# A change to a kernel

A Trainium2 kernel in raw Bass. Each change is traced through the code before it is run; then its result is given, and at the end why.

## The inputs

From the reference program:

~~~python
kernel_name = 'mk_recurrent_d1_jaxref_r4_507147'
_drawn_inputs = setup_inputs
def setup_inputs(seed: int=0):
    np.random.seed(seed)
    _w = jnp.asarray
    def _L0_attn_setup():
        import jax, jax.numpy as jnp
        import numpy as np
        import math
        NUM_RFS = 256
        DIM = 256
        OUT_DIM = 256
        B, S = (4, 512)
        def _rfs(xw, ab, AB, gs):
            dot_products = jnp.einsum('...d,rd->...r', xw, ab[:, None] * gs)
            correction = (0.5 * jnp.sum(xw * xw, axis=-1))[..., None] * (ab * ab)
            return 1.0 / math.sqrt(NUM_RFS) * AB * jnp.exp(dot_products - correction)
        key = jax.random.key(seed)
        k1, k2, k3, k4 = jax.random.split(key, 4)
        x = jax.random.normal(k1, (B, S, DIM), dtype=jnp.float32) * 0.03
        input_weights = jax.random.normal(k2, (OUT_DIM, DIM), dtype=jnp.float32) * 0.03
        xis = jax.random.uniform(k3, (NUM_RFS,), dtype=jnp.float32) * 0.5
        proj_matrix = jax.random.normal(k4, (NUM_RFS, DIM), dtype=jnp.float32)
        return {'x': x, 'input_weights': input_weights, 'xis': xis, 'proj_matrix': proj_matrix}
    _L0_attn_in = _L0_attn_setup()
    def _L0_ffn_setup():
        import jax, jax.numpy as jnp
        import numpy as np
        D_IN, D_HID = (256, 1024)
        def _ternary(key, shape):
            return jax.random.randint(key, shape, -1, 2).astype(jnp.float32)
        def _tlin(x, w, s):
            return jnp.einsum('bsi,oi->bso', x, w) * s
        key = jax.random.key(seed)
        ks = jax.random.split(key, 12)
        inv = lambda fan: 1.0 / np.sqrt(fan).astype(np.float32)
        return {'x': jax.random.normal(ks[0], (4, 512, D_IN), dtype=jnp.float32), 'w1_w': _ternary(ks[1], (D_HID, D_IN)), 'w1_s': jax.random.uniform(ks[2], (D_HID,), dtype=jnp.float32) * inv(D_IN), 'w2_w': _ternary(ks[3], (D_HID, D_IN)), 'w2_s': jax.random.uniform(ks[4], (D_HID,), dtype=jnp.float32) * inv(D_IN), 'h1_w': _ternary(ks[5], (D_HID, D_HID)), 'h1_s': jax.random.uniform(ks[6], (D_HID,), dtype=jnp.float32) * inv(D_HID), 'h2_w': _ternary(ks[7], (D_HID, D_HID)), 'h2_s': jax.random.uniform(ks[8], (D_HID,), dtype=jnp.float32) * inv(D_HID), 'w3_w': _ternary(ks[9], (D_IN, D_HID)), 'w3_s': jax.random.uniform(ks[10], (D_IN,), dtype=jnp.float32) * inv(D_HID)}
    _L0_ffn_in = _L0_ffn_setup()
    _d = {'L0_attn_x': _L0_attn_in['x'], 'L0_attn_input_weights': _L0_attn_in['input_weights'], 'L0_attn_xis': _L0_attn_in['xis'], 'L0_attn_proj_matrix': _L0_attn_in['proj_matrix'], 'L0_ffn_w1_w': _L0_ffn_in['w1_w'], 'L0_ffn_w1_s': _L0_ffn_in['w1_s'], 'L0_ffn_w2_w': _L0_ffn_in['w2_w'], 'L0_ffn_w2_s': _L0_ffn_in['w2_s'], 'L0_ffn_h1_w': _L0_ffn_in['h1_w'], 'L0_ffn_h1_s': _L0_ffn_in['h1_s'], 'L0_ffn_h2_w': _L0_ffn_in['h2_w'], 'L0_ffn_h2_s': _L0_ffn_in['h2_s'], 'L0_ffn_w3_w': _L0_ffn_in['w3_w'], 'L0_ffn_w3_s': _L0_ffn_in['w3_s']}
    _x0 = _d['L0_attn_x']
    _d['L0_attn_x'] = jax.random.normal(jax.random.fold_in(jax.random.key(seed), 1), (8, 1024, 256), dtype=_x0.dtype)
    del _x0
    return _d
def setup_inputs(seed=0):
    import zlib
    import numpy as np
    out = dict(_drawn_inputs(seed))
    spreads = {}
    factors = {}
    for name, (base, spread) in spreads.items():
        noise = np.random.default_rng([zlib.crc32(name.encode()), seed]).standard_normal(out[name].shape)
        drawn = base * np.exp(spread * noise) if base else spread * noise
        out[name] = jnp.asarray(drawn.astype(out[name].dtype))
    for name, factor in factors.items():
        out[name] = (out[name] * factor).astype(out[name].dtype)
    return out
~~~

## The kernel

This version passes the check below. Parts that the changes do not touch are left out, as marked.

~~~python
from contextlib import ExitStack
import concourse.bass as bass
from concourse import mybir
P = 128
D = 256
H = 1024
R = 256
T = 512
NB = T // P
KD = D // P
KH = H // P
RSQRT_SEED = float(0x5F3759DF)
ALU = mybir.AluOpType
ACT = mybir.ActivationFunctionType
F32 = mybir.dt.float32
F32R = mybir.dt.float32r
I32 = mybir.dt.int32
FF, DOT, H1, H2, USES = "gated", "features", "hidden 1", "hidden 2", 26
FIRST = {FF: 0, H1: 8, DOT: 16, H2: 18}
LATER = {FF: 0, DOT: 8, H1: 10, H2: 18}
NSTAGE = 3
PAIRS = [(2, 3), (6, 7), (0, 1)]
BANK_DOT = (6, 7)
BANK_XT = (6, 7)
# ... lines 25 to 38 stand in the diff
    out += [("h1", k) for k in range(KH)] + [("h2", k) for k in range(KH)]
    out += [("w3", k) for k in range(0, KH, 4)]
    return out
def build(nc, x, win, proj, cols_in, w3s_in, wT, out):
    NT = x.shape[0] // T
    chunks = layer_chunks()
    n_of = {name: sum(c[0] == name for c in chunks) for name in ("w1", "w2", "h1", "h2", "w3")}
    cover = [n_of["w1"] + n_of["w2"], n_of["h1"], n_of["h2"] + n_of["w3"]]
    upto = [cover[0], cover[0] + cover[1], sum(cover)]
    with ExitStack() as ctx:
        def sb(name, shape, dt=F32):
            return ctx.enter_context(nc.sbuf_tensor(name, shape, dt))
        def sem(name):
            return ctx.enter_context(nc.semaphore(name))
        W = {
            "w1": sb("w1", [P, KD, H], F32R), "w2": sb("w2", [P, KD, H], F32R),
            "h1": sb("h1", [P, KH, H], F32R), "h2": sb("h2", [P, KH, H], F32R),
            "w3": sb("w3", [P, KH, D], F32R),
        }
        PT = sb("PT", [P, 2, KD, R], F32R)
        WS = sb("WS", [P, 2, KD, D], F32R)
        with nc.sbuf_tensor("land", [P, KH, 1024], F32) as land:
            pass
        bufB = sb("bufB", [P, KH, 2, T], F32R)
        A = [sb("bufA", [P, KH, 2, T], F32R), bufB]
        xT = sb("xT", [P, KD, 2, T], F32R)
        F = sb("F", [P, KD, 2, T], F32R)
        qrow = sb("qrow", [P, T])
        stage = sb("stage", [P, NSTAGE, T])
        xin = sb("xin", [P, NB, D])
        res = sb("res", [P, NB, D])
        yt = sb("yt", [P, 2, T])
        WF = sb("WF", [P, KD, D])
        qw = sb("qw", [P, D])
        piece = sb("piece", [P, 2, 256])
        lo = sb("lo", [P, 2, 256], F32R)
        QB = sb("QB", [P, NB, P])
        cols = sb("cols", [P, 34])
        w3s = sb("w3s", [P, D])
        ident = sb("ident", [P, P])
        ones = sb("ones", [P, 1])
        ck = sb("ck", [P, 32])
        ckr = sb("ckr", [P, 3])
        flags = sb("flags", [1, 3], I32)
        st = sb("st", [P, NB, 6])
        mv = sb("mv", [P, NB, 2])
        sm = sb("sm", [P, 4, NB])
        ss = sb("ss", [P, NB])
        ssw = sb("ssw", [P, KD])
        ab2 = sb("ab2", [P, KD])
        amp = sb("amp", [P, 3, KD])
        ps = ctx.enter_context(nc.psum_tensor("ps", [P, 8, T], F32))
        s_par = sem("s_par")
        s_pj = sem("s_pj")
        s_w3s = sem("s_w3s")
        s_wi = sem("s_wi")
        s_x = sem("s_x")
        s_res = sem("s_res")
        s_out = sem("s_out")
        g_cst = sem("g_cst")
        p_pw = sem("p_pw")
        p_qw = sem("p_qw")
        p_fl = sem("p_fl")
        p_dw = sem("p_dw")
        p_xT = sem("p_xT")
        p_q = sem("p_q")
        p_st = sem("p_st")
        p_y = sem("p_y")
        p_s = sem("p_s")
        a_ck = sem("a_ck")
        a_ab = sem("a_ab")
        a_pj = sem("a_pj")
# ... lines 111 to 116 stand in the diff
        v_ck = sem("v_ck")
        v_qw = sem("v_qw")
        v_pt = sem("v_pt")
        v_dw = sem("v_dw")
        v_wt = sem("v_wt")
        v_ckr = sem("v_ckr")
        v_fl = sem("v_fl")
        v_xn = sem("v_xn")
        v_qb = sem("v_qb")
        v_qr = sem("v_qr")
        v_xT = sem("v_xT")
        v_b = sem("v_b")
        v_e = sem("v_e")
        v_st = sem("v_st")
        v_y = sem("v_y")
        v_o = sem("v_o")
        lay = ("ff", "h1", "h2", "w3")
        g_raw = {n: [sem(f"g_raw_{n}{i}") for i in range(2)] for n in lay}
        g_lo = {n: sem("g_lo_" + n) for n in lay}
        p_us = {n: sem("p_us_" + n) for n in lay}
        def scale_col(layer, m):
            return cols[:, 8 * layer + m:8 * layer + m + 1]
        xis = cols[:, 32:34]
        def buf(t, layer):
            return A[(3 * t + layer) % 2]
        NS = KH + 2
        flat = [v[:, :, :].rearrange("p a b -> p (a b)") for v in (res, yt)]
        slots = [land[:, k, :] for k in range(KH)] + flat
        s_ck = [sem(f"s_ck{i}") for i in range(NS)]
        slot_of = [0, 1, 2, 3, 4, 5, 6, 7, 0, 1, 2, 3, 4, 5, 6, 7, 4, 5, 6, 7, 8, 9]
        assert len(slot_of) == len(chunks)
        def landed(i):
            return s_ck[slot_of[i]], 16 * slot_of[:i + 1].count(slot_of[i])
        def in_slot_before(i):
            return max((j for j in range(i) if slot_of[j] == slot_of[i]), default=None)
        pj = slots[8].rearrange("p (a b) -> p a b", a=4)[:, 0:2, :]
        wi = slots[9].rearrange("p (a b) -> p a b", a=4)[:, 0:2, :]
        QBw = slots[9][:, 2 * D:3 * D].rearrange("p (a b) -> p a b", a=2)
# ... lines 155 to 160 stand in the diff
            if name == "w3":
                return W[name][:, k:k + 4, :].rearrange("p a b -> p (a b)")
            return W[name][:, k, :]
        @block.sync
        def _(sp):
            sp.dma_start(xin[:, :, :], x_t[0]).then_inc(s_x, 16)
            sp.dma_start(cols[:, :], cols_in).then_inc(s_par, 16)
            sp.dma_start(pj[:, :, :], proj.rearrange("(a p) d -> p a d", p=P)).then_inc(s_pj, 16)
            sp.dma_start(wi[:, :, :], win.rearrange("(a p) d -> p a d", p=P)).then_inc(s_wi, 16)
            def load_x(t):
                sp.wait_ge(p_xT, t)
                sp.wait_ge(a_sq, NB * t)
                sp.dma_start(xin[:, :, :], x_t[t]).then_inc(s_x, 16)
            for i, (name, k) in enumerate(chunks):
                if slot_of[i] == 8:
                    sp.wait_ge(p_qw, 1)
                    sp.wait_ge(a_sqw, 2)
                if in_slot_before(i) is not None:
                    sp.wait_ge(v_ck, in_slot_before(i) + 1)
                n = 4 if name == "w3" else 1
                sp.dma_start(slots[slot_of[i]].rearrange("p (a b) -> p a b", a=n),
                             w_kpm[name][:, k:k + n, :]).then_inc(landed(i)[0], 16)
                if i + 1 == upto[0]:
                    sp.dma_start(w3s[:, :], w3s_in).then_inc(s_w3s, 16)
                if i + 1 == upto[1] and NT > 1:
                    load_x(1)
            sp.wait_ge(v_ck, len(chunks))
            def store(t):
                for j in range(2):
                    sp.wait_ge(v_o, 2 * t + j + 1)
                    sp.dma_start(o_t[t][:, 2 * j:2 * j + 2, :], res[:, 2 * j:2 * j + 2, :]).then_inc(s_out, 16)
            for t in range(NT):
                if t:
                    store(t - 1)
                    sp.wait_ge(s_out, 32 * t)
                sp.dma_start(res[:, :, :], x_t[t]).then_inc(s_res, 16)
                if t + 2 < NT:
                    load_x(t + 2)
            store(NT - 1)
            sp.wait_ge(s_out, 32 * NT)
        @block.gpsimd
        def _(pool):
            pool.memset(ident[:, :], 0.0).then_inc(g_cst, 1)
            pool.memset(ones[:, :], 1.0).then_inc(g_cst, 1)
            pool.wait_ge(g_cst, 2)
            pool.affine_select(out=ident[:, :], in_=ident[:, :], compare_op=ALU.not_equal, fill=1.0,
                               base=0, pattern=[[-1, P]], channel_multiplier=1).then_inc(g_cst, 1)
            def stream(name, t, pieces):
# ... lines 209 to 216 left out
                for c, (_, rounded) in enumerate(pieces):
# ... lines 218 to 224 left out
                    dst = lo[:, c % 2, :].rearrange("p (a b) -> p a b", a=a)
                    pool.tensor_tensor(dst, slot, rounded.bitcast(F32), ALU.subtract).then_inc(g_lo[name], 1)
            def pieces_of(name, m):
                blk = slice(m * P, (m + 1) * P)
                return [(w_kpm[name][:, k:k + 2, blk], W[name][:, k:k + 2, blk])
                        for k in range(0, w_kpm[name].shape[1], 2)]
            pieces = {n: [q for m in range(KH) for q in pieces_of(n, m)] for n in ("h1", "h2")}
            pieces["ff"] = [q for m in range(KH) for n in ("w1", "w2") for q in pieces_of(n, m)]
            pieces["w3"] = [(w_kpm["w3"][:, k:k + 1, :], W["w3"][:, k:k + 1, :])
                            for b in range(NB) for k in range(KH)]
            def load_flag(n):
                pool.wait_ge(v_fl, n + 1)
                return pool.value_load(flags[0:1, n:n + 1])
            rounds = {}
            for t in range(NT + 1):
                if t == 0:
                    rounds[0] = load_flag(0)
                if t < NT:
                    with pool.If(rounds[0] > 0):
                        if t:
                            pool.wait_ge(p_st, USES * t)
                        stream("ff", t, pieces["ff"])
                if t:
                    with pool.If(rounds[2] > 0):
                        pool.wait_ge(p_st, USES * t + (KH if t < NT else 0))
                        stream("w3", t - 1, pieces["w3"])
                if t == NT:
                    break
                if t == 0:
                    rounds[1] = load_flag(1)
                with pool.If(rounds[1] > 0):
                    pool.wait_ge(p_st, use(t, H1))
                    stream("h1", t, pieces["h1"])
                if t == 0:
                    rounds[2] = load_flag(2)
                with pool.If(rounds[2] > 0):
                    pool.wait_ge(p_st, use(t, H2))
                    stream("h2", t, pieces["h2"])
        @block.tensor
        def _(pe):
            def transposes(dst, src, blk):
                for b in range(src.shape[1]):
                    last = pe.transpose(dst[:, b * P:(b + 1) * P], src[:, b, blk * P:(blk + 1) * P], ident[:, :])
                return last
            def load_flag(n):
                pe.wait_ge(v_fl, n + 1)
# ... lines 271 to 277 stand in the diff
                                   for kd in range(KD) for wh in range(2) for xh in range(2)])
            def turn_x(t):
                pe.wait_ge(v_xn, t + 1)
                if t:
                    pe.wait_ge(v_e, KD * t)
                for kd in range(KD):
                    last = transposes(ps[:, BANK_XT[kd], :], xin, kd)
                last.then_inc(p_xT, 1)
            def turn_norms(t):
                pe.wait_ge(v_qb, t + 1)
# ... lines 288 to 323 stand in the diff
                        if t == 0 and m == 2:
# ... lines 325 to 337 stand in the diff
                            more.append((name, 4 * KH * t + 4 * m + kc,
                                         [(lo[:, kc % 2, q * P:(q + 1) * P], act[:, 2 * kc + q, h, :])
# ... lines 340 to 358 stand in the diff
                for b in range(NB):
                    if b == 0:
                        pe.wait_ge(v_st, use(t, DOT, KD))
                        if t == 0:
                            pe.wait_ge(v_wt, 2)
                        else:
                            pe.wait_ge(v_o, 2 * t)
                    if b == 2 and t + 1 < NT:
                        pe.wait_ge(v_qr, t + 2)
                    tok = slice(b * P, (b + 1) * P)
                    terms = [(F[:, r, h, tok], WS[:, g, r, :]) for r in range(KD) for h in range(2) for g in range(2)]
                    last = group(ps[:, BANK_S[b // 2], (b % 2) * D:(b % 2 + 1) * D], terms)
                    if b % 2:
                        last.then_inc(p_s, 1)
            def either(flag, layer):
                with pe.If(flag > 0):
# ... lines 375 to 403 stand in the diff
                    either(rounds[2], lambda general: down(t - 1, general))
                if t == NT:
                    break
                if t:
# ... lines 408 to 416 stand in the diff
                    pe.wait_ge(a_st, use(t, H1, 7))
                    flag_sum(2)
                    for r in range(KD):
                        dot(ps[:, BANK_DW, r * D:(r + 1) * D], r, F, D).then_inc(p_dw, 1)
                    dots(t)
                if t + 1 < NT:
                    turn_x(t + 1)
                    turn_norms(t + 1)
                if t:
                    mix(t)
                if t == 0:
                    rounds[2] = load_flag(2)
                either(rounds[2], lambda general: hidden(t, 1, general))
                if t == 0:
                    mix(t)
        TAKE = {"start": [cover[0]], FF: [1] * KH, H1: [2, 2, 2, 1, 1, 1, 1, 0]}
        assert sum(TAKE[FF]) == cover[1] and sum(TAKE[H1]) == cover[2]
        @block.scalar
        def _(act):
            at = iter(range(len(chunks)))
            def take(n):
                for i in [next(at) for _ in range(n)]:
                    act.wait_ge(*landed(i))
                    act.activation(chunk_dst(i), slots[slot_of[i]], ACT.Identity).then_inc(a_ck, 1)
            def to_stage(i, bank, func, scale=1.0):
                act.wait_ge(p_st, i + 1)
                if i >= NSTAGE:
                    act.wait_ge(v_st, i - NSTAGE + 1)
                act.activation(stage[:, i % NSTAGE, :], ps[:, bank, :], func, scale=scale).then_inc(a_st, 1)
            def squares(dst, src, scratch, signal, before):
# ... lines 447 to 452 stand in the diff
                    act.wait_ge(v_qb, t)
                    act.wait_ge(v_o, 2 * (t - 1))
                    act.wait_ge(v_qr, t)
                for b in range(NB):
                    squares(ss[:, b:b + 1], xin[:, b, :], 0, a_sq, NB * t + b)
            def features(t):
                for r in range(KD):
                    act.wait_ge(v_e, KD * t + r + 1)
                    full = stage[:, use(t, DOT, r) % NSTAGE, :]
                    act.activation(full, full, ACT.Exp).then_inc(a_st, 1)
            def hidden(t, layer):
# ... lines 464 to 470 stand in the diff
            act.activation(amp[:, 0, :], xis, ACT.Exp).then_inc(a_ab, 1)
            act.wait_ge(s_pj, 16)
            for a in range(KD):
                act.activation(pj[:, a, :], pj[:, a, :], ACT.Copy, scale=xis[:, a:a + 1]).then_inc(a_pj, 1)
# ... lines 475 to 489 stand in the diff
                        act.activation(yt[:, j, :], yt[:, j, :], ACT.Silu).then_inc(a_y, 1)
                if t == NT:
                    break
                if t:
                    features(t)
                hidden(t, 0)
                if t == 0:
                    for r in range(KD):
                        act.wait_ge(v_dw, r + 1)
                        act.activation(WF[:, r, :], WF[:, r, :], ACT.Exp).then_inc(a_ew, 1)
                    features(t)
                hidden(t, 1)
        @block.vector
        def _(dve):
            chained = [0]
            def link(ins):
                chained[0] += 1
                ins.then_inc(v_c, 1)
                dve.wait_ge(v_c, chained[0])
            at = iter(range(len(chunks)))
            def take(n):
                for i in [next(at) for _ in range(n)]:
                    dve.wait_ge(a_ck, i + 1)
                    slot = slots[slot_of[i]]
                    dve.scalar_tensor_tensor(out=slot, in0=slot, scalar=1.0,
                                             in1=chunk_dst(i).bitcast(F32), op0=ALU.mult, op1=ALU.not_equal,
                                             accum_out=ck[:, i:i + 1]).then_inc(v_ck, 1)
                    if i + 1 in upto:
                        n = upto.index(i + 1)
                        dve.wait_ge(v_ck, i + 1)
                        dve.reduce_sum(ckr[:, n:n + 1], ck[:, upto[n] - cover[n]:upto[n]],
                                       mybir.AxisListType.X).then_inc(v_ckr, 1)
                        waiting.append(n)
            waiting = []
# ... lines 524 to 530 stand in the diff
            def norm_cols(dst, sums):
                for b in range(dst.shape[1]):
                    last = dve.tensor_scalar(dst[:, b, :], sums[:, b:b + 1].to_broadcast([P, P]), -0.5, None, ALU.mult)
                return last
            def exponent(out, prods, r, norm):
                return dve.scalar_tensor_tensor(out=out, in0=norm, scalar=ab2[:, r:r + 1], in1=prods,
                                                op0=ALU.mult, op1=ALU.add)
            def stats(t, b):
                if b == 0:
                    dve.wait_ge(s_x, 16 * (t + 1))
                link(dve.bn_stats(st[:, b, :], xin[:, b, :]))
                return dve.bn_aggr(mv[:, b, :], st[:, b, :])
            def rstd():
                var, y, u = sm[:, 0, :], sm[:, 1, :], sm[:, 2, :]
                link(dve.tensor_scalar(var, mv[:, :, 1], 1e-5, None, ALU.add))
                link(dve.tensor_scalar(y.bitcast(I32), var.bitcast(I32), 1, None, ALU.logical_shift_right))
                link(dve.tensor_scalar(y.bitcast(I32), y.bitcast(I32), -1.0, RSQRT_SEED, ALU.mult, ALU.add))
                for _ in range(3):
                    link(dve.scalar_tensor_tensor(out=u, in0=y, scalar=-0.5, in1=y, op0=ALU.mult, op1=ALU.mult))
                    link(dve.tensor_tensor(u, u, var, ALU.mult))
                    link(dve.scalar_tensor_tensor(out=y, in0=u, scalar=1.5, in1=y, op0=ALU.add, op1=ALU.mult))
            def normalise(t, b):
                return dve.tensor_scalar(xin[:, b, :], xin[:, b, :], mv[:, b, 0:1], sm[:, 1, b:b + 1],
                                         ALU.subtract, ALU.mult)
            def part(t, n):
                if n < 4:
                    last = stats(t, n)
                    if n == 3:
                        link(last)
                elif n == 4:
                    rstd()
                    for b in range(NB):
                        last = normalise(t, b)
                    last.then_inc(v_xn, 1)
                elif n == 6:
                    dve.wait_ge(a_sq, NB * (t + 1))
# ... lines 567 to 575 stand in the diff
                dve.tensor_copy(qrow[:, :], ps[:, BANK_Q, :]).then_inc(v_qr, 1)
            def final(t):
                dve.wait_ge(s_res, 16 * (t + 1))
                for j in range(2):
                    dve.wait_ge(a_y, 2 * t + j + 1)
                    dve.wait_ge(p_s, 2 * t + j + 1)
                    link(dve.tensor_tensor(yt[:, j, :], yt[:, j, :], ps[:, BANK_S[j], :], ALU.mult))
                    o = res[:, 2 * j:2 * j + 2, :].rearrange("p a b -> p (a b)")
                    dve.tensor_tensor(o, o, yt[:, j, :], ALU.add).then_inc(v_o, 1)
            def exponents(t):
                for r in range(KD):
                    i = use(t, DOT, r)
                    dve.wait_ge(p_st, i + 1)
                    dve.wait_ge(v_st, i - NSTAGE + 1)
                    exponent(stage[:, i % NSTAGE, :], ps[:, BANK_DOT[r], :], r, qrow[:, :]).then_inc(v_e, 1)
            def features(t):
                for r in range(KD):
                    i = use(t, DOT, r)
                    dve.wait_ge(a_st, i + 1)
# ... lines 595 to 610 stand in the diff
                    if t == 0 and layer == 0:
                        take(TAKE[H1][m])
                        dve.wait_ge(v_ck, cover[0] + cover[1] + sum(TAKE[H1][:m + 1]))
                    dve.wait_ge(a_st, i + 1)
                    h = buf(t, 1 + layer)
                    split(h[:, m, 0, :], h[:, m, 1, :], stage[:, i % NSTAGE, :]).then_inc(v_st, 1)
                    if layer == 0 and m < 7 and t + 1 < NT:
                        part(t + 1, m)
            for n in range(5):
                part(0, n)
# ... lines 621 to 632 stand in the diff
                        i = use(t, FF, m)
                        if t == 0:
                            take(TAKE[FF][m])
                        full = stage[:, i % NSTAGE, :]
                        dve.wait_ge(a_st, i + 1)
                        dve.scalar_tensor_tensor(out=full, in0=ps[:, PAIRS[m % 3][1], :], scalar=scale_col(1, m),
# ... lines 639 to 645 stand in the diff
                        dve.wait_ge(p_y, 2 * (t - 1) + j + 1)
                        for b in range(2):
                            half = slice(b * D, (b + 1) * D)
                            last = dve.tensor_tensor(yt[:, j, half], ps[:, BANK_Y[j], half], w3s[:, :], ALU.mult)
                        last.then_inc(v_y, 1)
                if t == NT:
                    final(t - 1)
                    break
                if t:
# ... lines 655 to 665 stand in the diff
                    dve.wait_ge(p_dw, 2)
                    for r in range(KD):
                        exponent(WF[:, r, :], ps[:, BANK_DW, r * D:(r + 1) * D], r, qw[:, :]).then_inc(v_dw, 1)
                    dve.wait_ge(a_ab, 1)
                    link(dve.tensor_scalar(amp[:, 1, :], amp[:, 0, :], 1.0 / 16.0, None, ALU.mult))
                    link(dve.tensor_tensor(amp[:, 2, :], amp[:, 1, :], amp[:, 1, :], ALU.mult))
                    exponents(t)
                    features(t)
                if t + 1 < NT:
                    norm_row(t + 1)
                    turned(t + 1)
                if t == 0:
                    for r in range(KD):
                        dve.wait_ge(a_ew, r + 1)
                        w = WF[:, r, :]
                        link(dve.tensor_scalar(w, w, amp[:, 2, r:r + 1], None, ALU.mult))
                        split(WS[:, 0, r, :], WS[:, 1, r, :], w).then_inc(v_wt, 1)
                hidden(t, 1)
def kernel(**inputs):
    import numpy as np
    import concourse.bacc as bacc
    from concourse.bass_utils import run_bass_kernel_spmd as run
    a = {k.removeprefix("L0_"): np.asarray(v) for k, v in inputs.items()}
    x = a["attn_x"]
    def by_partition(v):
        return v.reshape(-1, P).T
    arrays = {
        "in_x": x.reshape(-1, D),
        "in_win": a["attn_input_weights"],
        "in_proj": a["attn_proj_matrix"],
        "in_cols": np.concatenate([by_partition(a[n]) for n in
                                   ("ffn_w1_s", "ffn_w2_s", "ffn_h1_s", "ffn_h2_s", "attn_xis")], axis=1),
        "in_w3s": np.broadcast_to(a["ffn_w3_s"], (P, D)),
    }
    for n in ("w1", "w2", "h1", "h2", "w3"):
        arrays["in_" + n] = a[f"ffn_{n}_w"].T
# ... lines 702 to 706 left out
    build(nc, t["in_x"], t["in_win"], t["in_proj"], t["in_cols"], t["in_w3s"],
          {n: t["in_" + n] for n in ("w1", "w2", "h1", "h2", "w3")}, out)
    r = run(nc, [arrays], core_ids=[0])
    return r.results[0]["out_0"].reshape(x.shape)
~~~

## The check

Each version is built for the chip and then run in the instruction-level simulator with its race detector on. The run must end, and the outputs must be finite and agree with the reference within bounds. A version can fail by a data race, a semaphore race, a deadlock, NaN or inf, wrong values, a read of memory that it has not written, or a refusal by the build. The simulator fills memory that was never written with NaN and refuses most reads of bytes that still belong to an earlier tile.

## Change 1, to the kernel above

~~~diff
--- before.py
+++ after.py
@@ -25,14 +25,17 @@
 BANK_Y = (0, 1)
 BANK_S = (4, 5)
 BANK_Q = 5
-BANK_FLAG = 3
+BANK_FLAG = (1, 1, 3)
 BANK_PT = 4
 BANK_WT = 0
-BANK_QW = 7
+BANK_QW = 1
 BANK_DW = 0
+BANK_BESIDE = (4, 5)
 def use(t, what, m=0):
     return USES * t + (LATER if t else FIRST)[what] + m
-def hidden_bank(m):
+def hidden_bank(t, layer, m):
+    if t == 0 and layer == 0 and m < len(BANK_BESIDE):
+        return BANK_BESIDE[m]
     return (m + 2) % 4
 def layer_chunks():
     out = [("w1", k) for k in range(KD)] + [("w2", k) for k in range(KD)]
@@ -111,6 +114,7 @@
         a_sqw = sem("a_sqw")
         a_sq = sem("a_sq")
         a_ew = sem("a_ew")
+        a_hi = sem("a_hi")
         a_st = sem("a_st")
         a_y = sem("a_y")
         v_c = sem("v_c")
@@ -155,6 +159,8 @@
         w_kpm = {n: w.rearrange("(k p) m -> p k m", p=P) for n, w in wT.items()}
         x_t = x.rearrange("(t p b) d -> t p b d", p=P, b=NB)
         o_t = out.rearrange("(t p b) d -> t p b d", p=P, b=NB)
+        def in_halves(v):
+            return v.rearrange("p (a b) -> p a b", a=2)
         block = ctx.enter_context(nc.Block())
         def chunk_dst(i):
             name, k = chunks[i]
@@ -271,7 +277,7 @@
                 return pe.value_load(flags[0:1, n:n + 1])
             def flag_sum(n):
                 pe.wait_ge(v_ckr, n + 1)
-                pe.matmul(ps[0:1, BANK_FLAG, n:n + 1], ckr[:, n:n + 1], ones[:, :],
+                pe.matmul(ps[0:1, BANK_FLAG[n], n:n + 1], ckr[:, n:n + 1], ones[:, :],
                           start=True, stop=True).then_inc(p_fl, 1)
             def dot(dst, r, src, n):
                 return group(dst, [(PT[:, wh, kd, r * P:(r + 1) * P], src[:, kd, xh, 0:n])
@@ -288,36 +294,63 @@
                 if t:
                     pe.wait_ge(v_o, 2 * (t - 1))
                 transposes(ps[:, BANK_Q, :], QB, 0).then_inc(p_q, 1)
-            def group(dst, terms, more=()):
+            def begin(dst, terms):
+                for n, (stat, mov) in enumerate(terms):
+                    pe.matmul(dst, stat, mov, start=(n == 0), stop=False)
+            def group(dst, terms, more=(), begun=0):
                 for n, (stat, mov) in enumerate(terms[:-1]):
-                    pe.matmul(dst, stat, mov, start=(n == 0), stop=False)
+                    if n >= begun:
+                        pe.matmul(dst, stat, mov, start=(n == 0), stop=False)
                 for name, c, piece_terms in more:
                     pe.wait_ge(g_lo[name], c + 1)
                     for stat, mov in piece_terms:
                         mm = pe.matmul(dst, stat, mov, start=False, stop=False)
                     mm.then_inc(p_us[name], 1)
                 return pe.matmul(dst, *terms[-1], start=False, stop=True)
+            def gated_terms(name, m):
+                return [(W[name][:, k, m * P:(m + 1) * P], xT[:, k, xh, :]) for k in range(KD) for xh in range(2)]
+            def hidden_terms(name, act, m, ks=range(KH)):
+                return [(W[name][:, k, m * P:(m + 1) * P], act[:, k, h, :]) for k in ks for h in range(2)]
+            def beside(k):
+                if k == 0:
+                    pe.wait_ge(v_pt, 1)
+                    pe.wait_ge(v_qr, 1)
+                pe.wait_ge(a_ck, cover[0] + k + 1)
+                pe.wait_ge(v_st, k + 1)
+                for m, bank in enumerate(BANK_BESIDE):
+                    terms = hidden_terms("h1", buf(0, 0), m, [k])
+                    for n, (stat, mov) in enumerate(terms):
+                        if (k, n) != (KH - 1, 1):
+                            pe.matmul(ps[:, bank, :], stat, mov, start=(k == 0 and n == 0), stop=False)
             def gated(t, general):
                 for m in range(KH):
                     if m == 0 and t:
                         pe.wait_ge(a_st, use(t - 1, H2, 6))
                     elif m == 2 and t:
                         pe.wait_ge(a_st, USES * t)
+                    elif m == 2:
+                        pe.wait_ge(v_pt, 2)
+                        pe.wait_ge(v_qw, 2)
                     elif m >= 3:
                         pe.wait_ge(v_b, KH * t + m - 2)
-                    blk = slice(m * P, (m + 1) * P)
                     for n, name in enumerate(("w1", "w2")):
                         c = 2 * m + n
-                        terms = [(W[name][:, k, blk], xT[:, k, xh, :]) for k in range(KD) for xh in range(2)]
+                        terms = gated_terms(name, m)
                         more = [("ff", 2 * KH * t + c, [(lo[:, c % 2, k * P:(k + 1) * P], xT[:, k, xh, :])
                                                          for k in range(KD) for xh in range(2)])] if general else []
-                        last = group(ps[:, PAIRS[m % 3][n], :], terms, more)
+                        last = group(ps[:, PAIRS[m % 3][n], :], terms, more,
+                                     begun=len(terms) - 1 if t == 0 and m < AHEAD else 0)
                     last.then_inc(p_st, 1)
+                    if t == 0 and m >= LAG:
+                        beside(m - LAG)
             def hidden(t, layer, general):
                 name, what, before = (("h1", H1, FF), ("h2", H2, H1))[layer]
                 act = buf(t, layer)
                 for m in range(KH):
-                    if m >= 4:
+                    first = t == 0 and layer == 0
+                    if first and m < 6:
+                        pe.wait_ge(v_b, KH)
+                    elif m >= 4:
                         pe.wait_ge(a_st, use(t, what, m - 3))
                     elif layer == 1:
                         pe.wait_ge(a_st, use(t, H1, m + 5))
@@ -325,13 +358,9 @@
                             pe.wait_ge(v_dw, 2)
                     elif m == 0:
                         pe.wait_ge(v_b, KH * t + 7)
-                        if t == 0:
-                            pe.wait_ge(v_pt, 2)
-                            pe.wait_ge(v_qr, 1)
-                    elif m >= 2 and t:
+                    elif m >= 2:
                         pe.wait_ge(v_y, 2 * (t - 1) + m - 1)
-                    blk = slice(m * P, (m + 1) * P)
-                    terms = [(W[name][:, k, blk], act[:, k, h, :]) for k in range(KH) for h in range(2)]
+                    terms = hidden_terms(name, act, m)
                     more = []
                     if general:
                         for kc in range(KH // 2):
@@ -340,19 +369,27 @@
                                           for q in range(2) for h in range(2)]))
                     if m == 0:
                         pe.wait_ge(v_st, use(t, before, KH))
-                    group(ps[:, hidden_bank(m), :], terms, more).then_inc(p_st, 1)
+                    group(ps[:, hidden_bank(t, layer, m), :], terms, more,
+                          begun=len(terms) - 1 if first and m < len(BANK_BESIDE) else 0).then_inc(p_st, 1)
             def down(t, general):
                 act = buf(t, 2)
                 for b in range(NB):
+                    tok = slice(b * P, (b + 1) * P)
+                    dst = ps[:, BANK_Y[b // 2], (b % 2) * D:(b % 2 + 1) * D]
+                    terms = [(act[:, k, h, tok], W["w3"][:, k, :]) for k in range(KH) for h in range(2)]
+                    begun = 0
+                    if b == 0 and t + 1 == NT:
+                        begun = len(terms) - 2
+                        pe.wait_ge(a_st, USES * NT)
+                        pe.wait_ge(v_st, USES * NT - 1)
+                        begin(dst, terms[:begun])
                     if b == 0:
                         pe.wait_ge(v_st, USES * (t + 1))
                         if t + 1 < NT:
                             pe.wait_ge(v_b, KH * (t + 1) + 6)
-                    tok = slice(b * P, (b + 1) * P)
-                    terms = [(act[:, k, h, tok], W["w3"][:, k, :]) for k in range(KH) for h in range(2)]
                     more = [("w3", NB * KH * t + KH * b + k, [(act[:, k, h, tok], lo[:, k % 2, :]) for h in range(2)])
                             for k in range(KH)] if general else []
-                    last = group(ps[:, BANK_Y[b // 2], (b % 2) * D:(b % 2 + 1) * D], terms, more)
+                    last = group(dst, terms, more, begun)
                     if b % 2:
                         last.then_inc(p_y, 1)
             def mix(t):
@@ -375,29 +412,37 @@
                     layer(True)
                 with pe.Else():
                     layer(False)
-            pe.wait_ge(g_cst, 3)
             def turn_weights():
                 pe.wait_ge(a_pj, 2)
                 for kd in range(KD):
                     last = transposes(ps[:, BANK_PT, kd * R:(kd + 1) * R], pj, kd)
                 last.then_inc(p_pw, 1)
                 pe.wait_ge(s_wi, 16)
-                pe.wait_ge(v_b, KH)
                 for kd in range(KD):
                     last = transposes(ps[:, BANK_WT, kd * D:(kd + 1) * D], wi, kd)
                 last.then_inc(p_pw, 1)
+            def turn_weight_norms():
                 pe.wait_ge(v_qw, 1)
-                transposes(ps[:, BANK_QW, 0:D], QBw, 0).then_inc(p_qw, 1)
+                transposes(ps[:, BANK_QW, D:2 * D], QBw, 0).then_inc(p_qw, 1)
             def dots(t):
                 for r in range(KD):
                     dot(ps[:, BANK_DOT[r], :], r, xT, T).then_inc(p_st, 1)
+            AHEAD, LAG = 2, 4
+            pe.wait_ge(g_cst, 3)
             turn_x(0)
+            turn_weights()
             rounds = {}
             for t in range(NT + 1):
                 if t < NT:
                     pe.wait_ge(v_xT, 2 * (t + 1))
                     if t == 0:
+                        for m in range(AHEAD):
+                            for n, name in enumerate(("w1", "w2")):
+                                pe.wait_ge(a_ck, n_of["w1"] * (n + 1))
+                                begin(ps[:, PAIRS[m][n], :], gated_terms(name, m)[:-1])
                         flag_sum(0)
+                        turn_weight_norms()
+                        turn_norms(0)
                         rounds[0] = load_flag(0)
                     either(rounds[0], lambda general: gated(t, general))
                 if t:
@@ -408,9 +453,11 @@
                     pe.wait_ge(v_b, KH * (t + 1))
                     dots(t)
                 else:
-                    turn_weights()
-                    turn_norms(0)
-                    flag_sum(1)
+                    pe.wait_ge(v_b, 6)
+                    for k in range(KH - LAG, KH):
+                        if k == KH - 2:
+                            flag_sum(1)
+                        beside(k)
                     rounds[1] = load_flag(1)
                 either(rounds[1], lambda general: hidden(t, 0, general))
                 if t == 0:
@@ -447,6 +494,8 @@
                 if before:
                     act.wait_ge(signal, before)
                 act.activation(ps[:, BANK_Q, scratch:scratch + D], src, ACT.Square, accum_out=dst).then_inc(signal, 1)
+            def high(dst, full):
+                act.activation(dst, full, ACT.Identity).then_inc(a_hi, 1)
             def norms(t):
                 act.wait_ge(v_xn, t + 1)
                 if t:
@@ -464,7 +513,7 @@
                 for m in range(KH):
                     if t == 0 and layer == 0:
                         take(TAKE[H1][m])
-                    to_stage(use(t, (H1, H2)[layer], m), hidden_bank(m), ACT.Gelu, scale_col(2 + layer, m))
+                    to_stage(use(t, (H1, H2)[layer], m), hidden_bank(t, layer, m), ACT.Gelu, scale_col(2 + layer, m))
                     if layer == 0 and m == 5 and t + 1 < NT:
                         norms(t + 1)
             act.wait_ge(s_par, 16)
@@ -475,15 +524,25 @@
             act.wait_ge(s_wi, 16)
             for a in range(KD):
                 squares(ssw[:, a:a + 1], wi[:, a, :], D, a_sqw, a)
-            take(2)
+            take(TAKE["start"][0])
+            act.wait_ge(p_xT, 1)
+            for kd in range(KD):
+                high(xT[:, kd, 0, :], ps[:, BANK_XT[kd], :])
             norms(0)
-            take(TAKE["start"][0] - 2)
+            act.wait_ge(p_pw, 1)
+            high(PT[:, 0, :, :], in_halves(ps[:, BANK_PT, :]))
+            act.wait_ge(p_pw, 2)
+            high(F[:, :, 0, 0:D], in_halves(ps[:, BANK_WT, :]))
             for t in range(NT + 1):
                 if t < NT:
                     for m in range(KH):
                         if t == 0:
                             take(TAKE[FF][m])
                         to_stage(use(t, FF, m), PAIRS[m % 3][0], ACT.Silu, scale_col(0, m))
+                        if t == 0:
+                            for k in ([m - 1] if m else []) + ([m] if m == KH - 1 else []):
+                                act.wait_ge(v_b, k + 1)
+                                high(buf(0, 0)[:, k, 0, :], stage[:, use(0, FF, k) % NSTAGE, :])
                 if t:
                     for j in range(2):
                         act.wait_ge(v_y, 2 * (t - 1) + j + 1)
@@ -524,7 +583,7 @@
             def give_flag():
                 n = waiting.pop()
                 dve.wait_ge(p_fl, n + 1)
-                dve.tensor_copy(flags[0:1, n:n + 1], ps[0:1, BANK_FLAG, n:n + 1]).then_inc(v_fl, 1)
+                dve.tensor_copy(flags[0:1, n:n + 1], ps[0:1, BANK_FLAG[n], n:n + 1]).then_inc(v_fl, 1)
             def split(hi, rest, full):
                 link(dve.tensor_copy(hi, full))
                 return dve.tensor_tensor(rest, full, hi.bitcast(F32), ALU.subtract)
@@ -567,9 +626,15 @@
                     if t:
                         dve.wait_ge(p_q, t)
                     norm_cols(QB, ss).then_inc(v_qb, 1)
+            def rest(n, hi, lo_part, full):
+                dve.wait_ge(a_hi, n + 1)
+                return dve.tensor_tensor(lo_part, full, hi.bitcast(F32), ALU.subtract)
             def turned(t):
                 dve.wait_ge(p_xT, t + 1)
                 for kd in range(KD):
+                    if t == 0:
+                        rest(kd, xT[:, kd, 0, :], xT[:, kd, 1, :], ps[:, BANK_XT[kd], :]).then_inc(v_xT, 1)
+                        continue
                     split(xT[:, kd, 0, :], xT[:, kd, 1, :], ps[:, BANK_XT[kd], :]).then_inc(v_xT, 1)
             def norm_row(t):
                 dve.wait_ge(p_q, t + 1)
@@ -595,16 +660,12 @@
                     split(F[:, r, 0, :], F[:, r, 1, :], stage[:, i % NSTAGE, :]).then_inc(v_st, 1)
             def turned_weights(n):
                 if n == 0:
-                    dve.wait_ge(p_pw, 1)
-                    split(PT[:, 0, :, :], PT[:, 1, :, :],
-                          ps[:, BANK_PT, :].rearrange("p (a b) -> p a b", a=KD)).then_inc(v_pt, 1)
+                    rest(2, PT[:, 0, :, :], PT[:, 1, :, :], in_halves(ps[:, BANK_PT, :])).then_inc(v_pt, 1)
                 elif n == 1:
-                    dve.wait_ge(p_pw, 2)
-                    split(F[:, :, 0, 0:D], F[:, :, 1, 0:D],
-                          ps[:, BANK_WT, :].rearrange("p (a b) -> p a b", a=KD)).then_inc(v_pt, 1)
+                    rest(3, F[:, :, 0, 0:D], F[:, :, 1, 0:D], in_halves(ps[:, BANK_WT, :])).then_inc(v_pt, 1)
                 elif n == 2:
                     dve.wait_ge(p_qw, 1)
-                    dve.tensor_copy(qw[:, :], ps[:, BANK_QW, 0:D]).then_inc(v_qw, 1)
+                    dve.tensor_copy(qw[:, :], ps[:, BANK_QW, D:2 * D]).then_inc(v_qw, 1)
             def hidden(t, layer):
                 for m in range(KH):
                     i = use(t, (H1, H2)[layer], m)
@@ -621,12 +682,15 @@
             take(2)
             turned(0)
             take(TAKE["start"][0] - 2)
+            dve.wait_ge(a_sqw, 2)
+            norm_cols(QBw, ssw).then_inc(v_qw, 1)
+            part(0, 6)
             give_flag()
-            part(0, 6)
             dve.wait_ge(s_par, 16)
             dve.tensor_tensor(ab2[:, :], xis, xis, ALU.mult)
-            dve.wait_ge(a_sqw, 2)
-            norm_cols(QBw, ssw).then_inc(v_qw, 1)
+            for n in range(3):
+                turned_weights(n)
+            norm_row(0)
             for t in range(NT + 1):
                 if t < NT:
                     for m in range(KH):
@@ -639,7 +703,13 @@
                                                  in1=full, op0=ALU.mult, op1=ALU.mult).then_inc(v_b, 1)
                         dve.wait_ge(v_b, KH * t + m + 1)
                         h = buf(t, 0)
-                        split(h[:, m, 0, :], h[:, m, 1, :], full).then_inc(v_st, 1)
+                        if t:
+                            split(h[:, m, 0, :], h[:, m, 1, :], full).then_inc(v_st, 1)
+                        for k in ([m - 1] if m else []) + ([m] if m == KH - 1 else []) if t == 0 else []:
+                            if k == KH - 1:
+                                give_flag()
+                            rest(4 + k, h[:, k, 0, :], h[:, k, 1, :],
+                                 stage[:, use(0, FF, k) % NSTAGE, :]).then_inc(v_st, 1)
                 if t:
                     dve.wait_ge(s_w3s, 16)
                     for j in range(2):
@@ -655,11 +725,6 @@
                     exponents(t)
                     final(t - 1)
                     features(t)
-                else:
-                    give_flag()
-                    for n in range(3):
-                        turned_weights(n)
-                    norm_row(0)
                 hidden(t, 0)
                 if t == 0:
                     give_flag()
~~~

### Trace

1. The diff, in order.
 - Constants: `BANK_FLAG = (1, 1, 3)`, `BANK_QW = 1`, `BANK_BESIDE = (4, 5)`; `hidden_bank` gives banks 4, 5 to m=0, 1 of tile 0, layer 0.
 - New semaphore `a_hi`, view `in_halves`; `flag_sum` indexes a bank per flag.
 - PE: `begin`, `begun`, `beside`; new waits in `gated` and `hidden`; an early start in `down` for the last tile.
 - PE start: `turn_weights` directly after `turn_x(0)`, two gated blocks begun early, then `flag_sum(0)`, `turn_weight_norms`, `turn_norms(0)`, `load_flag(0)`. The tail of tile 0 runs `beside(4..7)` with `flag_sum(1)` inside.
 - ACT: `high` writes the rounded halves of xT, PT, F and bufA for tile 0; all four start chunks are taken first.
 - DVE: `rest` waits on `a_hi`; `QBw`, `part(0, 6)`, `give_flag` are reordered; weights and `norm_row(0)` come before the loop; `give_flag` also sits in m=7.

2. Does `a_hi` count correctly? ACT increments: xT kd=0 and 1 (1, 2), PT (3), F (4), then bufA k=0..7 (5..12). DVE waits: `rest(kd)` 1, 2; `rest(2)` 3; `rest(3)` 4; `rest(4 + k)` 5..12. One engine increments, in FIFO order. ACT and DVE reads of banks 6, 7, 4 and 0 are thereby separated bank by bank. The counts agree.

3. Can the prologue stop? DVE runs `part(0, 0..4)` to `v_xn` 1; PE turns x to `p_xT` 1. ACT's `take(4)` uses slots 0..3 as first uses, so it needs no `v_ck`. `high` twice satisfies `turned(0)`. `norms(0)` needs `v_xn` 1 only from the other engines, and gives `a_sq` 4 for `part(0, 6)`. PE's `turn_weights` needs `a_pj` 2 and `s_wi` 16, both earlier on ACT or sync. There is no cycle.

4. Early gated blocks. `pe.wait_ge(v_xT, 2)` precedes m=0 in banks 2, 3 and m=1 in banks 6, 7. Each `v_xT` follows both ACT's and DVE's reads of 6 and 7. The four terms minus the last are begun, with `begun = 3`, so only the last is issued later with `stop=True`. `a_ck` 2 and 4 cover w1 and w2. Each group owns its bank, so no `start` clears another's bits.

5. Gated m=2 uses banks 0, 1. `v_pt` 2 follows both reads of WT in bank 0, and `v_qw` 2 follows DVE's copy of `ps[:, BANK_QW, D:2 * D]` from bank 1. For m=3, `v_b` 1 frees banks 2, 3. At m=7, `v_b` 5 frees 6, 7.

6. Stage ring and `beside`. With m=3, ACT waits `v_st` 1; DVE gives that at its m=1, through `rest(4, ...)`. `beside(0)` runs after gated m=4 and waits `v_pt` 1 (bank 4 read), `v_qr` 1 (bank 5 read), `a_ck` 5, `v_st` 1. A middle trip, k=3 after m=7, waits `v_st` 4, given at DVE m=4. The last, k=7, waits `v_st` 8 and leaves out term (7, 1), which `group` issues with `begun=15`. Neither a term nor a bank is doubled.

7. Does flag 1 hang or collide? PE waits `v_b` 6, so gated m=5 in bank 1 is consumed. `beside(4)`, `beside(5)` need `v_st` 6, available at DVE m=6. `flag_sum(1)` needs `v_ckr` 2, made by DVE's take at m=7, before `give_flag` waits `p_fl` 2. `beside(6)`, `beside(7)` write banks 4, 5 only. Hidden m=3 reaches bank 1 after `load_flag(1)`, hence after the flag was read. This closes.

8. Hidden layer 0 of tile 0: banks 4, 5, 0, 1, 2, 3, 0, 1. m<6 waits `v_b` 8; m=6 waits `a_st` 11, which is m=2's read of bank 0; m=7 waits 12 for bank 1. Layer 1, m=0 waits `a_st` 13, which frees bank 2. Flag 2 in bank 3 comes after `a_st` 15, with `load_flag(2)` before bank 3 is written. `slot 8` waits `p_qw` 1, which now comes earlier. These hold.

9. `down` for the last tile: `begun` is 14, covering k=0..6. `v_st` 26·NT−1 supplies H2 m=0..6, and `a_st` 26·NT frees banks 0, 1. The two remaining terms follow the full `v_st`.

10. Is flag 0 safe in bank 1, now shared with QW? On PE:
 `flag_sum(0)` writes `ps[0:1, 1, 0:1]` and increments `p_fl`; next comes `pe.wait_ge(v_qw, 1)` and `transposes(ps[:, BANK_QW, D:2 * D], QBw, 0)`, writing bank 1, columns 256..511, all partitions; only later does `load_flag(0)` wait `v_fl` 1.
 On DVE: `norm_cols(QBw, ssw).then_inc(v_qw, 1)`, then `part(0, 6)`, then `give_flag()`, which waits `p_fl` 1 and reads `ps[0:1, 1, 0:1]`.
 The transposes need `v_qw` 1, raised before the flag read. The flag read needs `p_fl` 1, raised before the transposes. Neither `p_qw` is waited for before the read nor `v_fl` before the transposes.

11. Could another wait order them? `part(0, 6)` waits `a_sq` 4, from ACT's `norms(0)`, which of the other engines' semaphores waits only `v_xn` for tile 0. ACT's `high` calls wait `p_xT` and `p_pw`, both incremented before the QW transposes. `turn_norms(0)` comes after them on PE, and DVE's `p_q` wait is in `norm_row(0)`, after `give_flag`. So no chain closes it. The bytes are disjoint, but both touch bank 1 in the quadrant of partition 0. The Trainium skill's page on PSUM says a TensorE write and a VectorE access to one bank and quadrant at once collide even at disjoint columns, and asks for semaphores by bank. The earlier code kept flag 0 in bank 3 and QW in bank 7.

12. Ranking: the counts, accumulation groups, stage ring and waits for the other banks close. The open place is bank 1 in the prologue: an unordered TensorE write beside a VectorE read, present in the semaphore graph whatever the timing, though actual overlap depends on when ACT finishes `norms(0)`. The forecast is a reported PSUM bank conflict between the QW transposes and the copy of flag 0. The doubt is whether the detector judges by bank or by overlapping bytes.

Verdict before the run: it fails with a data race (chance of passing: 34 in 100).

### Result

The version failed with a data race.

~~~text
PsumBankConflict: PSUM bank conflict (core 0): DVE READ(ps) and the earlier PE WRITE(ps) both use PSUM bank 1, partitions 0-31, and nothing orders them: the earlier instruction is PE instruction #31 and engine DVE is only synchronized with PE instructions through #29.
Prior Instruction I-9557 :  PE Matmult out=[dt.float32@ps_set+896:[[4096, 128], [1, 128]]] in=[dt.float32@ident_set:[[128, 128], [1, 128]], dt.float32@yt_set+640:[[1024, 128], [1, 128]]] start_tensor_calc=True stop_tensor_calc=True is_transpose=True tile_size=(128, 128) tile_position=(0, 0)  update:S[p_qw]++1
Current Instruction I-33602 : DVE TensorCopy wait:S[p_fl]>=1 out=[dt.int32@flags_set:[[3, 1], [1, 1]]] in=[dt.float32@ps_set+512:[[4096, 1], [1, 1]]]  update:S[v_fl]++1
~~~

## Trying a fix

Steps 10 and 11 found this fault. PE instruction #31, a QW transpose that raises `p_qw`, writes bank 1 unordered against the DVE copy of flag 0, which waits only `p_fl` 1 and so knows PE through #29. A repair must make PE wait for `v_fl` 1 before those transposes; `load_flag(0)` already holds that wait.

~~~diff
--- before.py
+++ after.py
@@ -442,7 +442,7 @@
                                 begin(ps[:, PAIRS[m][n], :], gated_terms(name, m)[:-1])
                         flag_sum(0)
+                        rounds[0] = load_flag(0)
                         turn_weight_norms()
                         turn_norms(0)
-                        rounds[0] = load_flag(0)
                     either(rounds[0], lambda general: gated(t, general))
                 if t:
~~~

`load_flag(0)` now puts `v_fl` 1 ahead of both QW transposes, so the flag read precedes their writes. Before `give_flag`, DVE needs `a_sq` 4 and `p_fl` 1; neither depends on `p_qw` or `p_q`, so the new wait closes no cycle. Flag 1 reaches bank 1 after `v_b` 6 and is read before hidden m=3. The remaining risk is a second fault that this early stop hid, in `beside`, the early `down` or left-out lines. Chance of passing: 86 in 100.

The patched version passed the check.

The run confirms that the reported conflict is gone and that the new wait stops nothing; the patched version was not run on a chip. The patch cures the fault and gives up any overlap of `turn_norms(0)`, in bank 5, with the flag copy. "A repair must make PE wait" is too narrow: DVE could instead wait `p_qw` 1 before `give_flag()`, since `v_qw` 1 is raised earlier.

## Why change 1 failed

The deciding rule, stated by the message and by the Trainium skill's page on PSUM, is bank and quadrant, so disjoint columns do not help. Before the change two things, among others, protected these lines: the flag and the weight norms had separate banks, and `load_flag(0)`, with its wait for `v_fl` 1, came before the QW transposes. Of these two the patch restores only the second. The page measures such an overlap between TensorE and VectorE as a hardware error with wrong data, so on a chip the flag read could return wrong data when the two coincide (not run).

The trace in hindsight. The forecast of the trace was right. Step 10 decided it, by showing that neither `v_fl` stands before the transposes nor `p_qw` before the flag copy. Step 11 then excluded an indirect order through `a_sq`, `a_hi` or `p_q`, and applied the rule by bank and quadrant. Both steps hold. The result settles the doubt in step 12, "whether the detector judges by bank or by overlapping bytes": it judged by bank. The patched version passed, so the check found no second fault behind the first.

To carry over. When a change puts two PSUM results into one bank, or reorders the instructions that use them, check that every two accesses by different engines in one quadrant of that bank are ordered by waits, one way or the other, even at disjoint columns. A semaphore raised by the reading engine before its read, as `v_qw` here, does not give that order.
